# A change to a kernel

A Trainium2 kernel in raw Bass. Each change is traced through the code before it is run; then its result is given, and at the end why.

## The inputs

From the reference program:

~~~python
kernel_name = 'mk_recurrent_d1_jaxref_r8_50cd53'
~~~

The reference program's inputs, by name, type and shape:

~~~text
L0_attn_hidden_states: float32 [8, 512, 128]
L0_attn_Wq: float32 [256, 128]
L0_attn_bq: float32 [256]
L0_attn_Wk: float32 [256, 128]
L0_attn_bk: float32 [256]
L0_attn_Wv: float32 [256, 128]
L0_attn_bv: float32 [256]
L0_attn_Wo: float32 [128, 256]
L0_attn_bo: float32 [128]
L0_ffn_wq: float32 [128, 128]
L0_ffn_wk: float32 [128, 128]
L0_ffn_wv: float32 [128, 128]
L0_ffn_wp: float32 [128, 128]
L0_ffn_wo: float32 [128, 128]
L0_ffn_ln1_g: float32 [128]
L0_ffn_ln1_b: float32 [128]
L0_ffn_ln2_g: float32 [128]
L0_ffn_ln2_b: float32 [128]
L0_ffn_sel_w: float32 [128, 32]
L0_ffn_keys: float32 [32, 128, 128]
L0_ffn_values: float32 [32, 128, 128]
~~~

## The kernel

This version passes the check below. Parts that the changes do not touch are left out, as marked.

~~~python
from contextlib import ExitStack
import concourse.bass as bass
from concourse import mybir
F32 = mybir.dt.float32
FR = mybir.dt.float32r
U32 = mybir.dt.uint32
ALU = mybir.AluOpType
ACT = mybir.ActivationFunctionType
X = mybir.AxisListType.X
P = 128
B, S = 8, 512
T = S // P
H, HD = 16, 8
E, TOPK = 32, 4
NF = 59
RF = 2 * NF
RQ = RF + HD
RK = RQ + 1
QH = 4
NQ = H // QH
USLOTS = 3
PSLOTS = 8
EPS = 1e-5
HEAD_SCALE = float(HD) ** -0.5
MAIN_SCALE = float(P) ** -0.5
GUARD_AT = 6
SCORE_AT = 27
NT = H * T
TICKS = SCORE_AT + NT + 10
MAIN_GUARD, MAIN_ROW, MAIN_SCORE, MAIN_OUT = 0, 4, 11, 20
V_STATS1, V_MEAN1, V_NORM1, V_STATS2, V_MEAN2, V_NORM2 = 2, 3, 4, 5, 6, 7
PE_XN, ACT_XN, PE_Z, V_Z = 6, 7, 9, 10
PE_QK, ACT_QK, V_QK = 12, 13, 14
PE_Y, ACT_Y, V_VM0, PE_V, V_VM1, V_VHEAD = 16, 17, 17, 19, 20, 21
def position_constants():
# ... lines 36 to 50 left out
    at = f[:, None] * np.arange(S)[None, :]
# ... lines 52 to 54 left out
    return {
# ... lines 56 to 61 left out
        "c_iota": np.tile(np.arange(E, dtype=f32), (P, TOPK)),
    }
def build(nc, x, Wq, bq, Wk, bk, Wv, bv, Wo, bo, wq, wk, wv, wp, wo, ln1_g, ln1_b, ln2_g, ln2_b,
          sel_w, keys, values, c_span, c_cos, c_sin, c_key, c_ident, c_pick, c_iota, out):
    spill = nc.dram_tensor("spill", (4, P, S), F32, kind="Internal").ap()
    spill_w = nc.dram_tensor("spill_w", (2, P, 2 * RF), F32, kind="Internal").ap()
    spill_row = nc.dram_tensor("spill_row", (NQ, QH * T, P), F32, kind="Internal").ap()
    spill_main = nc.dram_tensor("spill_main", (T, P), F32, kind="Internal").ap()
    with ExitStack() as ctx:
        def sb(name, shape, dt=F32):
            return ctx.enter_context(nc.sbuf_tensor(name, shape, dt))
        def ps(name, shape, dt=F32):
            return ctx.enter_context(nc.psum_tensor(name, shape, dt))
        def sem(name):
            return ctx.enter_context(nc.semaphore(name))
# ... lines 77 to 85 left out
        prob = sb("prob", [P, PSLOTS, S])
# ... lines 87 to 92 left out
        wqF, wkF, wvF, woF = (sb(n, [P, P]) for n in ("wqF", "wkF", "wvF", "woF"))
        selF = sb("selF", [P, E])
        lnF = sb("lnF", [P, 4])
        keysF = sb("keysF", [P, E, P])
        valsF = sb("valsF", [P, E, P])
        cosT = sb("cosT", [RF, S])
        sinT = sb("sinT", [RF, S])
        pick32 = sb("pick32", [2 * E, E])
        pick = sb("pick", [2 * E, E], FR)
        iota = sb("iota", [P, TOPK, E])
        turn_w = sb("turn_w", [P, NQ, 2 * RF], FR)
# ... lines 104 to 120 left out
        u_hi = sb("u_hi", [P, USLOTS, QH, S], FR)
        u_lo = sb("u_lo", [P, USLOTS, QH, S], FR)
        w_hi, w_lo = u_lo[:, 0, 0, 0:2 * RF], u_lo[:, 0, 1, 0:2 * RF]
        q_hi, q_lo, k_hi, k_lo = (u_hi[:, USLOTS - 1, n, :] for n in range(4))
        k_hi4 = sb("k_hi4", [P, USLOTS, QH, S], FR)
        k_lo4 = sb("k_lo4", [P, USLOTS, QH, S], FR)
        rowmax = sb("rowmax", [P, 2, QH * T])
# ... lines 128 to 140 left out
        x2T = rot_a[:, 0, :]
# ... lines 142 to 145 left out
        topf = sb("topf", [P, T, 8])
        hit = attn[:, :, :, :].rearrange("p t h d -> p (t h d)").rearrange("p (t k e) -> p t k e", t=T, k=TOPK)
        gate = sb("gate", [P, T, E])
        gateT = u_hi[0:2 * E, 1, 1, :]
        hrelu, hgate = prob[:, 0:2, :], prob[:, 2:5, :]
        moeT = oT
        ps_turn = ps("ps_turn", [P, 2, S])
        ps_guard = ps("ps_guard", [P, 2, S])
        ps_score = ps("ps_score", [P, 2, S])
        ps_acc = ps("ps_acc", [P, 2, S])
        acc, mis = ps_acc[:, 0, :], ps_acc[:, 1, :]
        names = ("w_in x_in setup_pe setup_dve w_spilled w_turned dve_order xn_ready z_ready xnT_ps zT_ps xnT_ready "
                 "xfT_ready proj_ps proj_hi proj_done y_ready qk_spilled q_turned kq0 kq1 kq2 kq3 turn_ps rot_done "
                 "u_sum u_hi_done u_lo_done guard_ps max_done maxT_ps maxT_done row_out row_in score_ps exp_done pv_done "
                 "oT_done oTT_ps attn_done mg_ps mmax_done mmaxT_ps mmaxT_done mainrow_out mainrow_in main_done attnT_ps "
                 "attnT_ready wo_ps src2_ready z2T_ps vm_done x2T_ready logit_ps logit_ready esel_done gate_ready gateT_ps gateT_hi gateT_done "
                 "hid_ps relu_done gsel_ps hg_done moe_done moeT_ready moeTT_ps fvar_ready fvar_eps frstd_ready bvar_ready bvar_eps brstd_ready final_ready silu_in esig_done batch_done stored half_set x_free memset_done").split()
        s = {n: sem(n) for n in names}
        s_kq = [s[f"kq{i}"] for i in range(NQ)]
        per = dict(x_in=16, xn_ready=1, z_ready=1, xnT_ps=1, zT_ps=1, xnT_ready=1, xfT_ready=1,
                   proj_ps=6, proj_hi=2, proj_done=3, y_ready=1, qk_spilled=64, q_turned=16 * 12, kq=64,
                   turn_ps=2 * H, rot_done=2 * H, u_sum=H, u_hi_done=H, u_lo_done=H, guard_ps=NT, max_done=NT,
                   maxT_ps=NQ, maxT_done=NQ, row_in=16 * NQ, row_out=16 * NQ, mainrow_out=16, score_ps=NT + T, exp_done=NT + T, pv_done=NQ * T + T,
                   oT_done=NQ, oTT_ps=NQ, attn_done=NQ, mg_ps=T, mmax_done=T + 1, mmaxT_ps=1, mmaxT_done=1,
                   mainrow_in=16, main_done=1, attnT_ps=1, attnT_ready=1, wo_ps=1, src2_ready=1, z2T_ps=1,
                   x2T_ready=1, logit_ps=1, logit_ready=1, esel_done=1, gate_ready=1, gateT_ps=1, gateT_hi=1, gateT_done=1,
                   hid_ps=E, relu_done=E, gsel_ps=E, hg_done=E, moe_done=E, moeT_ready=1, moeTT_ps=1,
                   final_ready=1, fvar_ready=2, fvar_eps=2, frstd_ready=2, bvar_ready=1, bvar_eps=1, brstd_ready=1, vm_done=2, silu_in=1, esig_done=1, batch_done=1, stored=16, x_free=1)
        FLINK, NLINK = 2, 21
        NW = 30 * 16
        block = ctx.enter_context(nc.Block())
        def main_slot(jb):
            return jb
        def bank_of(n):
            return n % 2
        def pslot(n):
            return (n + T) % PSLOTS
        @block.sync
        def _(eng):
            def load(dst, src):
                eng.dma_start(dst, src).then_inc(s["w_in"], 16)
            eng.dma_start(xin[:, :, :], x[0].rearrange("(t p) d -> p t d", p=P)).then_inc(s["x_in"], 16)
# ... lines 188 to 201 left out
            load(cosT[:, :], c_cos)
            load(sinT[:, :], c_sin)
            load(key_table, c_key)
            load(pick32[:, :], c_pick)
            load(iota[:, :, :], c_iota.rearrange("p (k e) -> p k e", k=TOPK))
            load(keysF[:, :, :], keys.rearrange("e d h -> d e h"))
            load(valsF[:, :, :], values.rearrange("e h d -> h e d"))
            eng.wait_ge(s["setup_dve"], 6)
            eng.dma_start(spill_w[0], w_hi.bitcast(F32)).then_inc(s["w_spilled"], 16)
            eng.dma_start(spill_w[1], w_lo.bitcast(F32)).then_inc(s["w_spilled"], 16)
# ... lines 212 to 214 left out
                    src = spill_w[part].rearrange("(q g d) n -> g d q n", g=QH, d=HD)[g]
                    eng.dma_start(turn_w[32 * g + HD * r:32 * g + HD * (r + 1), :, :].bitcast(F32), src)\
                       .then_inc(s["w_turned"], 16)
            def front(b):
                def wait(name, k):
                    eng.wait_ge(s[name], b * per[name] + k)
                wait("proj_done", 2)
                for n, src in enumerate((q_hi, q_lo, k_hi, k_lo)):
                    eng.dma_start(spill[n], src.bitcast(F32)).then_inc(s["qk_spilled"], 16)
                wait("qk_spilled", 64)
                for g in range(QH):
                    for r, part in enumerate((0, 1, 0)):
                        src = spill[part].rearrange("(q g d) i -> g d q i", g=QH, d=HD)[g]
                        eng.dma_start(turn_q[32 * g + HD * r:32 * g + HD * (r + 1), :, :].bitcast(F32), src)\
                           .then_inc(s["q_turned"], 16)
                for q in range(USLOTS):
                    quad_rows(q)
            def quad_rows(q):
                for dst, part in ((u_hi, 0), (u_lo, 1), (k_hi4, 2), (k_lo4, 3)):
                    src = spill[part].rearrange("(q g d) i -> q d g i", g=QH, d=HD)[q]
                    eng.dma_start(dst[RF:RQ, q % USLOTS, :, :].bitcast(F32), src).then_inc(s_kq[q], 16)
            def batch(b, more):
                def wait(name, k):
                    eng.wait_ge(s[name], b * per[name] + k)
                def guard_row(q):
                    wait("maxT_done", q + 1)
                    eng.dma_start(spill_row[q], rowmaxT[:, q % 2, :].bitcast(F32)).then_inc(s["row_out"], 16)
                    wait("row_out", 16 * (q + 1))
                    eng.dma_start(u_hi[RQ:RK, q % USLOTS, :, :].bitcast(F32),
                                  spill_row[q].rearrange("(o g t) i -> o g (t i)", o=1, g=QH)).then_inc(s["row_in"], 16)
                if more:
                    wait("x_free", 1)
                    load_x(b + 1)
                wait("mmaxT_done", 1)
                eng.dma_start(spill_main, mainrowT[:, :].bitcast(F32)).then_inc(s["mainrow_out"], 16)
                wait("mainrow_out", 16)
                eng.dma_start(mainrow.bitcast(F32), spill_main.rearrange("(o t) i -> o (t i)", o=1))\
                    .then_inc(s["mainrow_in"], 16)
                guard_row(0)
                guard_row(1)
                wait("score_ps", T + 16 * (NQ - USLOTS))
                quad_rows(NQ - 1)
                guard_row(2)
                guard_row(3)
                if more:
                    front(b + 1)
                wait("batch_done", 2)
                eng.dma_start(out[b].rearrange("(t p) d -> p t d", p=P), res[:, :, :]).then_inc(s["stored"], 16)
            def load_x(b):
                eng.dma_start(xin[:, :, :], x[b].rearrange("(t p) d -> p t d", p=P)).then_inc(s["x_in"], 16)
            front(0)
            with eng.Fori(0, B - 1) as b:
                batch(b, True)
            batch(B - 1, False)
            eng.wait_ge(s["stored"], 16 * (B + 1))
        @block.tensor
        def _(eng):
            mm, tr = eng.matmul, eng.transpose
            eng.wait_ge(s["w_in"], NW)
            for c in range(2):
                tr(ps_turn[:, 0, c * P:(c + 1) * P], WoA[:, c * P:(c + 1) * P], ident[:, :])
# ... lines 276 to 295 left out
            def front(b, at):
                def wait(name, k):
                    eng.wait_ge(s[name], b * per[name] + k)
                def values_main(c):
                    for t in range(2 * c, 2 * c + 2):
                        tail = mm(ps_turn[:, 1 - c, (t % 2) * (P + 1):(t % 2 + 1) * (P + 1)],
                                  xnT[:, t * P:(t + 1) * P], wvo[:, :], start=t % 2 == 0, stop=t % 2 == 1,
                                  skip_group_check=True)
                    tail.then_inc(s["proj_ps"], 1)
                if at == PE_XN:
                    wait("xn_ready", 1)
                    for t in range(T):
                        tail = tr(ps_turn[:, 0, t * P:(t + 1) * P], xn[:, t, :], ident[:, :])
                    tail.then_inc(s["xnT_ps"], 1)
                if at == PE_Z:
                    wait("z_ready", 1)
                    for t in range(T):
                        tail = tr(ps_turn[:, 1, t * P:(t + 1) * P], zn[:, t, :], ident[:, :])
                    tail.then_inc(s["zT_ps"], 1)
                if at == PE_QK:
                    wait("xnT_ready", 1)
                    wait("xfT_ready", 1)
                    mm(ps_turn[:, 0, :], wqF[:, :], xfT[:, :], start=True, stop=True).then_inc(s["proj_ps"], 1)
                    mm(ps_turn[:, 1, :], wkF[:, :], xfT[:, :], start=True, stop=True).then_inc(s["proj_ps"], 1)
                if at == PE_Y:
                    wait("proj_done", 1)
                    mm(ps_turn[:, 0, :], wqk[:, :], xnT[:, :], start=True, stop=True).then_inc(s["proj_ps"], 1)
                    wait("proj_done", 2)
                    values_main(0)
                if at == PE_V:
                    wait("y_ready", 1)
                    values_main(1)
                    wait("vm_done", 1)
                    for t in range(T):
                        tail = mm(ps_turn[:, 1, t * P:(t + 1) * P], xfT[:, t * P:(t + 1) * P], wvF[:, :],
                                  start=t == 0, stop=t == T - 1, skip_group_check=True)
                    tail.then_inc(s["proj_ps"], 1)
            def batch(b, more):
                def wait(name, k):
                    eng.wait_ge(s[name], b * per[name] + k)
                for tick in range(TICKS):
# ... lines 337 to 383 left out
                    if 0 <= n < NT:
# ... lines 385 to 390 left out
                        ko = slice(jb * P, (jb + 1) * P)
                        o = ps_score[:, bank_of(n), :]
                        mm(o, k_hi4[0:RK, slot, g, ko], u_hi[0:RK, slot, g, :], start=True, stop=False)
                        mm(o, k_hi4[0:RK, slot, g, ko], u_lo[0:RK, slot, g, :], start=False, stop=False)
                        mm(o, k_lo4[0:RK, slot, g, ko], u_hi[0:RK, slot, g, :], start=False, stop=True)\
                            .then_inc(s["score_ps"], 1)
                    n = tick - GUARD_AT
                    if 0 <= n < NT:
# ... lines 399 to 402 left out
                        if n % 16 == 0:
                            eng.wait_ge(s_kq[q], b * per["kq"] + 64)
                        if n >= 2:
                            wait("max_done", n - 1)
# ... lines 407 to 454 left out
                for t in range(T):
                    tail = tr(mis[:, t * P:(t + 1) * P], zn[:, t, :], ident[:, :])
                tail.then_inc(s["z2T_ps"], 1)
                wait("x2T_ready", 1)
                for t in range(T):
                    tail = mm(acc[:, t * E:(t + 1) * E], x2T[:, t * P:(t + 1) * P], selF[:, :],
                              start=t == 0, stop=t == T - 1, skip_group_check=True)
                tail.then_inc(s["logit_ps"], 1)
                def hidden(e):
                    if e >= 2:
                        wait("relu_done", e - 1)
                    mm(ps_score[:, e % 2, :], keysF[:, e, :], x2T, start=True, stop=True)\
                        .then_inc(s["hid_ps"], 1)
                hidden(0)
                hidden(1)
                wait("gate_ready", 1)
                for t in range(T):
                    tail = tr(mis[0:E, t * P:(t + 1) * P], gate[:, t, :], ident[:, :])
                tail.then_inc(s["gateT_ps"], 1)
                wait("gateT_done", 1)
                for e in range(E + 2):
                    if more:
                        front(b + 1, e)
                    if e < E:
                        if e >= 2:
                            hidden(e)
                            wait("hg_done", e - 1)
                        mm(ps_guard[:, e % 2, :], pick[:, e:e + 1].to_broadcast([2 * E, P]), gateT[:, :],
                           start=True, stop=True).then_inc(s["gsel_ps"], 1)
                    if e >= 2:
                        f = e - 2
                        wait("hg_done", f + 1)
                        if f == 0:
                            wait("esel_done", 1)
                        mm(acc, valsF[:, f, :], hgate[:, f % 3, :], start=f == 0, stop=f == E - 1)\
                            .then_inc(s["moe_done"], 1)
                wait("moeT_ready", 1)
                for t in range(T):
# ... lines 493 to 500 left out
        def _(eng):
            V = eng
            def setup(ins):
                ins.then_inc(s["setup_dve"], 1)
            V.memset(k_hi4[96:P, :, :, :].bitcast(F32), 1.0).then_inc(s["memset_done"], 1)
            V.memset(k_lo4[96:P, :, :, :].bitcast(F32), 0.0).then_inc(s["memset_done"], 1)
            V.memset(u_lo[96:P, :, :, :].bitcast(F32), 0.0).then_inc(s["memset_done"], 1)
            V.memset(vhead[:, :, :], 1.0).then_inc(s["memset_done"], 1)
            V.memset(vmain[:, :, :], 1.0).then_inc(s["memset_done"], 1)
            V.memset(ones_row[:, :].bitcast(F32), 1.0).then_inc(s["memset_done"], 1)
            V.wait_ge(s["memset_done"], 6)
            V.wait_ge(s["w_in"], NW)
            V.wait_ge(s["setup_pe"], 1)
            setup(V.tensor_copy(WoT[:, :, :], ps_turn[:, 0, 0:2 * P].rearrange("p (c n) -> p c n", c=2)))
            setup(V.tensor_copy(w_hi, ps_turn[:, 1, 0:2 * RF]))
            setup(V.tensor_copy(k_hi4[0:RF, 0, 0, :], key_table))
            setup(V.tensor_copy(pick[:, :], pick32[:, :]))
            V.wait_ge(s["setup_dve"], 4)
            setup(V.tensor_tensor(w_lo, ps_turn[:, 1, 0:2 * RF], w_hi.bitcast(F32), ALU.subtract))
            setup(V.tensor_tensor(k_lo4[0:RF, 0, 0, :], key_table, k_hi4[0:RF, 0, 0, :].bitcast(F32),
# ... lines 521 to 536 left out
            def link(ins, fixed=False):
                links[0] += 1
                ins.then_inc(s["dve_order"], 1)
                eng.wait_ge(s["dve_order"], chain[0] + links[0])
                if fixed:
                    V.memset(carrier[:, :], 0.0)
            def norm_stats(src):
                for t in range(T):
                    i = V.bn_stats(stats[:, t, :], src[:, t, :])
                link(i, fixed=True)
            def norm_mean(ready):
                for t in range(T):
                    i = V.bn_aggr(mv[:, t, :], stats[:, t, :])
                i.then_inc(s[ready], 1)
            def norm_apply(dst, src, done):
                for t in range(T):
                    i = V.tensor_scalar(dst[:, t, :], src[:, t, :], mv[:, t, 0:1], rstd[:, t:t + 1],
                                        ALU.subtract, ALU.mult)
                i.then_inc(s[done], 1)
            def front(b, at):
                def wait(name, k):
                    eng.wait_ge(s[name], b * per[name] + k)
                def values_main(c):
                    wait("proj_ps", 4 + c)
                    pv = ps_turn[:, 1 - c, 0:2 * (P + 1)].rearrange("p (t n) -> p t n", t=2)
                    V.tensor_copy(vmain[:, 2 * c:2 * c + 2, 0:P], pv[:, :, 0:P])
                    return V.tensor_scalar(cmain[:, 2 * c:2 * c + 2], pv[:, :, P], bqbk[:, 0:1], None, ALU.add)\
                        .then_inc(s["vm_done"], 1)
                if at == V_STATS1:
                    wait("x_in", 16)
                    norm_stats(xin)
                if at == V_MEAN1:
                    norm_mean("fvar_ready")
                if at == V_NORM1:
                    wait("frstd_ready", 1)
                    norm_apply(xn, xin, "xn_ready")
                if at == V_STATS2:
                    wait("xn_ready", 1)
                    V.memset(carrier[:, :], 0.0)
                    norm_stats(xn)
                if at == V_MEAN2:
                    norm_mean("fvar_ready")
                if at == V_NORM2:
                    wait("frstd_ready", 2)
                    norm_apply(zn, xn, "z_ready")
                if at == V_Z:
                    wait("zT_ps", 1)
                    V.tensor_scalar(xfT[:, :], ps_turn[:, 1, :], lnF[:, 0:1], lnF[:, 1:2], ALU.mult, ALU.add)\
                        .then_inc(s["xfT_ready"], 1)
                if at == V_QK:
                    for n, (lo, hi) in enumerate(((q_lo, q_hi), (k_lo, k_hi))):
                        wait("proj_hi", n + 1)
                        V.tensor_tensor(lo, ps_turn[:, n, :], hi.bitcast(F32), ALU.subtract)\
                            .then_inc(s["proj_done"], 1)
                if at == V_VM0:
                    values_main(0)
                if at == V_VM1:
                    values_main(1)
                if at == V_VHEAD:
                    wait("proj_ps", 6)
                    V.tensor_copy(vhead[:, :, 0:H * (HD + 1)].rearrange("p t (h c) -> p t h c", h=H)[:, :, :, 0:HD],
                                  ps_turn[:, 1, :].rearrange("p (t h c) -> p t h c", t=T, h=H))\
                        .then_inc(s["proj_done"], 1)
            def batch(b, more):
                def wait(name, k):
                    eng.wait_ge(s[name], b * per[name] + k)
# ... lines 603 to 681 left out
                link(V.tensor_reduce(selx[:, :, :], hit[:, :, :, :].rearrange("p t k e -> p t e k"), X, ALU.add))
                V.tensor_tensor(gate[:, :, :], sel[:, :, :], selx[:, :, :], ALU.mult).then_inc(s["gate_ready"], 1)
                wait("gateT_hi", 1)
                V.tensor_tensor(gateT[E:2 * E, :], mis[0:E, :], gateT[0:E, :].bitcast(F32), ALU.subtract)\
                    .then_inc(s["gateT_done"], 1)
                for e in range(E):
                    if more:
                        front(b + 1, e)
                    wait("relu_done", e + 1)
                    wait("gsel_ps", e + 1)
                    if e >= 3:
                        wait("moe_done", e - 2)
                    V.tensor_tensor(hgate[:, e % 3, :], ps_guard[:, e % 2, :], hrelu[:, e % 2, :], ALU.mult)\
                        .then_inc(s["hg_done"], 1)
                tmp = attn[:, :, :, :].rearrange("p t h d -> p t (h d)")
                wait("moeTT_ps", 1)
                V.tensor_tensor(src2[:, :, :], mis.rearrange("p (t d) -> p t d", t=T), src2[:, :, :], ALU.add)\
                    .then_inc(s["final_ready"], 1)
                wait("final_ready", 1)
                V.tensor_scalar(tmp, src2[:, :, :], -87.0, None, ALU.max).then_inc(s["silu_in"], 1)
                link(V.tensor_tensor(src2[:, :, :], src2[:, :, :], smain[:, :, :], ALU.mult))
                wait("esig_done", 1)
# ... lines 704 to 708 left out
                assert not more or links[0] == NLINK, links[0]
            for at in range(E):
                front(0, at)
            assert links[0] == FLINK, links[0]
            with eng.Fori(0, B - 1) as b:
                batch(b, True)
            batch(B - 1, False)
        @block.scalar
        def _(eng):
            def front(b, at):
                def wait(name, k):
                    eng.wait_ge(s[name], b * per[name] + k)
                if at == ACT_XN:
                    wait("xnT_ps", 1)
                    eng.activation(xnT[:, :], ps_turn[:, 0, :], ACT.Copy).then_inc(s["xnT_ready"], 1)
                if at == ACT_QK:
                    for n, hi in enumerate((q_hi, k_hi)):
                        wait("proj_ps", n + 1)
                        eng.activation(hi, ps_turn[:, n, :], ACT.Copy).then_inc(s["proj_hi"], 1)
                if at == ACT_Y:
                    wait("proj_ps", 3)
                    eng.activation(yT[:, :], ps_turn[:, 0, :], ACT.Identity, bias=y_bias[:, 0:1])\
                        .then_inc(s["y_ready"], 1)
            def batch(b, more):
                def wait(name, k):
                    eng.wait_ge(s[name], b * per[name] + k)
                for tick in range(TICKS):
# ... lines 736 to 769 left out
                    if n >= 0 and n % 16 == 0 and n // 16 < NQ:
                        q = n // 16
                        wait("pv_done", T + T * (q + 1))
                        if q >= 1:
                            wait("oTT_ps", q)
                        eng.activation(oT[:, :], acc, ACT.Copy).then_inc(s["oT_done"], 1)
                wait("attnT_ps", 1)
                eng.activation(attnT[:, :], mis, ACT.Copy).then_inc(s["attnT_ready"], 1)
                wait("logit_ready", 1)
                eng.activation(sel[:, :, :], selx[:, :, :], ACT.Exp, scale=-1.0)\
                    .then_inc(s["esel_done"], 1)
                for e in range(E):
                    if e == 2:
                        wait("gateT_ps", 1)
                        eng.activation(gateT[0:E, :], mis[0:E, :], ACT.Copy).then_inc(s["gateT_hi"], 1)
                    if more:
                        front(b + 1, e)
                    wait("hid_ps", e + 1)
                    if e >= 2:
                        wait("hg_done", e - 1)
                    eng.activation(hrelu[:, e % 2, :], ps_score[:, e % 2, :], ACT.Relu).then_inc(s["relu_done"], 1)
                wait("moe_done", E)
                eng.activation(moeT[:, :], acc, ACT.Copy).then_inc(s["moeT_ready"], 1)
                wait("silu_in", 1)
                eng.activation(oT[:, :].rearrange("p (t d) -> p t d", t=T),
                               attn[:, :, :, :].rearrange("p t h d -> p t (h d)"), ACT.Exp, scale=-1.0)\
                    .then_inc(s["esig_done"], 1)
            for at in range(E):
                front(0, at)
            with eng.Fori(0, B - 1) as b:
                batch(b, True)
            batch(B - 1, False)
        @block.gpsimd
        def _(eng):
# ... lines 804 to 806 left out
            def root(b, side, n):
                def wait(name, k):
                    eng.wait_ge(s[name], b * per[name] + k)
                wait(side + "var_ready", n)
                eng.tensor_tensor(var_eps[:, :], mv[:, :, 1], eps[:, :], ALU.add).then_inc(s[side + "var_eps"], 1)
                wait(side + "var_eps", n)
                eng.tensor_tensor(rstd[:, :], var_eps[:, :], minus_half[:, :], ALU.pow)\
                   .then_inc(s[side + "rstd_ready"], 1)
            def batch(b, more):
                def wait(name, k):
                    eng.wait_ge(s[name], b * per[name] + k)
                def add(h):
                    wait("rot_done", 2 * h + 2)
                    eng.tensor_tensor(rot_a[0:RF, h % 2, :], rot_a[0:RF, h % 2, :], rot_b[0:RF, h % 2, :], ALU.add)\
                       .then_inc(s["u_sum"], 1)
                def low(h):
                    q = h // QH
                    wait("u_hi_done", h + 1)
                    if q >= USLOTS:
                        wait("score_ps", T + 16 * (q - USLOTS + 1))
                    eng.tensor_tensor(u_lo[0:RF, q % USLOTS, h % QH, :], rot_a[0:RF, h % 2, :],
                                      u_hi[0:RF, q % USLOTS, h % QH, :].bitcast(F32), ALU.subtract)\
                       .then_inc(s["u_lo_done"], 1)
                add(0)
                for h in range(H):
                    if h + 1 < H:
                        add(h + 1)
                    low(h)
                root(b, "b", 1)
                if more:
                    root(b + 1, "f", 1)
                    root(b + 1, "f", 2)
            root(0, "f", 1)
            root(0, "f", 2)
            with eng.Fori(0, B - 1) as b:
                batch(b, True)
            batch(B - 1, False)
_INS = ['L0_attn_hidden_states', 'L0_attn_Wq', 'L0_attn_bq', 'L0_attn_Wk', 'L0_attn_bk', 'L0_attn_Wv', 'L0_attn_bv',
        'L0_attn_Wo', 'L0_attn_bo', 'L0_ffn_wq', 'L0_ffn_wk', 'L0_ffn_wv', 'L0_ffn_wp', 'L0_ffn_wo', 'L0_ffn_ln1_g',
        'L0_ffn_ln1_b', 'L0_ffn_ln2_g', 'L0_ffn_ln2_b', 'L0_ffn_sel_w', 'L0_ffn_keys', 'L0_ffn_values']
_CONSTS = ["c_span", "c_cos", "c_sin", "c_key", "c_ident", "c_pick", "c_iota"]
def kernel(**inputs):
# ... lines 849 to 855 left out
    for name in _INS + _CONSTS:
        a = _np.ascontiguousarray(inputs[name] if name in inputs else tables[name])
        arrays[f"in_{name}_dram"] = a
        args.append(nc.dram_tensor(f"in_{name}_dram", a.shape, _mybir.dt.from_np(a.dtype), kind="ExternalInput").ap())
    args.append(nc.dram_tensor("out_0_dram", (B, S, P), F32, kind="ExternalOutput").ap())
# ... lines 861 to 864 left out
~~~

## The check

Each version is built for the chip and then run in the instruction-level simulator with its race detector on. The run must end, and the outputs must be finite and agree with the reference within bounds. A version can fail by a data race, a semaphore race, a deadlock, NaN or inf, wrong values, a read of memory that it has not written, or a refusal by the build. The simulator fills memory that was never written with NaN and refuses most reads of bytes that still belong to an earlier tile. The race detector takes semaphore waits and drains, with what follows from them, as order. Queue order serves between TensorE's matmuls and transposes, except in the row-tile case below; on another engine it does not order a compute instruction's write after an earlier compute instruction's read, whatever the distance. It also counts as data races, when nothing orders them, two engines on one PSUM bank and 32-partition quadrant, reads included; two matmuls from different row tiles of one tiling mode into one bank and quadrant; and two Pool instructions in which different Q7 cores both read or both write the same 16 partitions, the cores being counted from each operand's start partition. A wait on an engine's compute instruction covers its earlier compute instructions. Most reads of SBUF or PSUM bytes last written under another tensor's name are refused, padding included.

## Change 1, to the kernel above

~~~diff
--- before.py
+++ after.py
@@ -18,6 +18,8 @@
 RK = RQ + 1
 QH = 4
 NQ = H // QH
+CE = S // P
+NC = E // CE
 USLOTS = 3
 PSLOTS = 8
 EPS = 1e-5
@@ -29,6 +31,7 @@
 TICKS = SCORE_AT + NT + 10
 MAIN_GUARD, MAIN_ROW, MAIN_SCORE, MAIN_OUT = 0, 4, 11, 20
 V_STATS1, V_MEAN1, V_NORM1, V_STATS2, V_MEAN2, V_NORM2 = 2, 3, 4, 5, 6, 7
+LAG = 3
 PE_XN, ACT_XN, PE_Z, V_Z = 6, 7, 9, 10
 PE_QK, ACT_QK, V_QK = 12, 13, 14
 PE_Y, ACT_Y, V_VM0, PE_V, V_VM1, V_VHEAD = 16, 17, 17, 19, 20, 21
@@ -65,6 +68,8 @@
           sel_w, keys, values, c_span, c_cos, c_sin, c_key, c_ident, c_pick, c_iota, out):
     spill = nc.dram_tensor("spill", (4, P, S), F32, kind="Internal").ap()
     spill_w = nc.dram_tensor("spill_w", (2, P, 2 * RF), F32, kind="Internal").ap()
+    low_keys = nc.dram_tensor("low_keys", (P, NC, S), F32, kind="Internal").ap()
+    low_vals = nc.dram_tensor("low_vals", (P, NC, S), F32, kind="Internal").ap()
     spill_row = nc.dram_tensor("spill_row", (NQ, QH * T, P), F32, kind="Internal").ap()
     spill_main = nc.dram_tensor("spill_main", (T, P), F32, kind="Internal").ap()
     with ExitStack() as ctx:
@@ -93,11 +98,10 @@
         wqF, wkF, wvF, woF = (sb(n, [P, P]) for n in ("wqF", "wkF", "wvF", "woF"))
         selF = sb("selF", [P, E])
         lnF = sb("lnF", [P, 4])
-        keysF = sb("keysF", [P, E, P])
-        valsF = sb("valsF", [P, E, P])
+        keys_hi = sb("keys_hi", [P, E, P], FR)
+        vals_hi = sb("vals_hi", [P, E, P], FR)
         cosT = sb("cosT", [RF, S])
         sinT = sb("sinT", [RF, S])
-        pick32 = sb("pick32", [2 * E, E])
         pick = sb("pick", [2 * E, E], FR)
         iota = sb("iota", [P, TOPK, E])
         turn_w = sb("turn_w", [P, NQ, 2 * RF], FR)
@@ -121,6 +125,13 @@
         u_hi = sb("u_hi", [P, USLOTS, QH, S], FR)
         u_lo = sb("u_lo", [P, USLOTS, QH, S], FR)
         w_hi, w_lo = u_lo[:, 0, 0, 0:2 * RF], u_lo[:, 0, 1, 0:2 * RF]
+        def keys_lo(e):
+            c, o = e // CE, e % CE * P
+            return u_lo[:, 1 + c // QH, c % QH, o:o + P]
+        def vals_lo(e):
+            return u_lo[:, 0, e // CE % QH, e % CE * P:(e % CE + 1) * P]
+        vals_low_stage = u_hi[:, 0:2, :, :].rearrange("p u g i -> p (u g) i")
+        keys_low_stage = u_lo[:, 1:3, :, :].rearrange("p u g i -> p (u g) i")
         q_hi, q_lo, k_hi, k_lo = (u_hi[:, USLOTS - 1, n, :] for n in range(4))
         k_hi4 = sb("k_hi4", [P, USLOTS, QH, S], FR)
         k_lo4 = sb("k_lo4", [P, USLOTS, QH, S], FR)
@@ -146,8 +157,12 @@
         topf = sb("topf", [P, T, 8])
         hit = attn[:, :, :, :].rearrange("p t h d -> p (t h d)").rearrange("p (t k e) -> p t k e", t=T, k=TOPK)
         gate = sb("gate", [P, T, E])
-        gateT = u_hi[0:2 * E, 1, 1, :]
-        hrelu, hgate = prob[:, 0:2, :], prob[:, 2:5, :]
+        pick32 = gate[0:2 * E, 0, :]
+        gateT = sb("gateT", [2 * E, S], FR)
+        hid = prob[:, 0:3, :]
+        hid_hi = (u_hi[:, 0, 0, :], u_hi[:, 0, 1, :], u_hi[:, 1, 0, :])
+        hid_lo = (u_hi[:, 0, 2, :], u_hi[:, 0, 3, :], u_hi[:, 1, 1, :])
+        x2_hi, x2_lo = u_hi[:, 1, 2, :], u_hi[:, 1, 3, :]
         moeT = oT
         ps_turn = ps("ps_turn", [P, 2, S])
         ps_guard = ps("ps_guard", [P, 2, S])
@@ -158,7 +173,7 @@
                  "xfT_ready proj_ps proj_hi proj_done y_ready qk_spilled q_turned kq0 kq1 kq2 kq3 turn_ps rot_done "
                  "u_sum u_hi_done u_lo_done guard_ps max_done maxT_ps maxT_done row_out row_in score_ps exp_done pv_done "
                  "oT_done oTT_ps attn_done mg_ps mmax_done mmaxT_ps mmaxT_done mainrow_out mainrow_in main_done attnT_ps "
-                 "attnT_ready wo_ps src2_ready z2T_ps vm_done x2T_ready logit_ps logit_ready esel_done gate_ready gateT_ps gateT_hi gateT_done "
+                 "attnT_ready wo_ps src2_ready z2T_ps vm_done x2T_ready x2_hi_done x2_lo_done hid_hi_done hid_lo_done keys_in vals_in weights_hi weights_lo low_spilled keys_lo_in vals_lo_in logit_ps logit_ready esel_done gate_ready gateT_ps gateT_hi gateT_done "
                  "hid_ps relu_done gsel_ps hg_done moe_done moeT_ready moeTT_ps fvar_ready fvar_eps frstd_ready bvar_ready bvar_eps brstd_ready final_ready silu_in esig_done batch_done stored half_set x_free memset_done").split()
         s = {n: sem(n) for n in names}
         s_kq = [s[f"kq{i}"] for i in range(NQ)]
@@ -168,11 +183,11 @@
                    maxT_ps=NQ, maxT_done=NQ, row_in=16 * NQ, row_out=16 * NQ, mainrow_out=16, score_ps=NT + T, exp_done=NT + T, pv_done=NQ * T + T,
                    oT_done=NQ, oTT_ps=NQ, attn_done=NQ, mg_ps=T, mmax_done=T + 1, mmaxT_ps=1, mmaxT_done=1,
                    mainrow_in=16, main_done=1, attnT_ps=1, attnT_ready=1, wo_ps=1, src2_ready=1, z2T_ps=1,
-                   x2T_ready=1, logit_ps=1, logit_ready=1, esel_done=1, gate_ready=1, gateT_ps=1, gateT_hi=1, gateT_done=1,
+                   x2T_ready=1, x2_hi_done=1, x2_lo_done=1, hid_hi_done=E, hid_lo_done=E, keys_lo_in=32, vals_lo_in=16 * (1 + NC - QH), logit_ps=1, logit_ready=1, esel_done=1, gate_ready=1, gateT_ps=1, gateT_hi=1, gateT_done=1,
                    hid_ps=E, relu_done=E, gsel_ps=E, hg_done=E, moe_done=E, moeT_ready=1, moeTT_ps=1,
                    final_ready=1, fvar_ready=2, fvar_eps=2, frstd_ready=2, bvar_ready=1, bvar_eps=1, brstd_ready=1, vm_done=2, silu_in=1, esig_done=1, batch_done=1, stored=16, x_free=1)
         FLINK, NLINK = 2, 21
-        NW = 30 * 16
+        NW = 28 * 16
         block = ctx.enter_context(nc.Block())
         def main_slot(jb):
             return jb
@@ -202,10 +217,10 @@
             load(cosT[:, :], c_cos)
             load(sinT[:, :], c_sin)
             load(key_table, c_key)
-            load(pick32[:, :], c_pick)
+            load(pick32, c_pick)
             load(iota[:, :, :], c_iota.rearrange("p (k e) -> p k e", k=TOPK))
-            load(keysF[:, :, :], keys.rearrange("e d h -> d e h"))
-            load(valsF[:, :, :], values.rearrange("e h d -> h e d"))
+            eng.dma_start(prob[:, :, :].rearrange("p c (e h) -> p (c e) h", h=P), keys.rearrange("e d h -> d e h"))\
+                .then_inc(s["keys_in"], 16)
             eng.wait_ge(s["setup_dve"], 6)
             eng.dma_start(spill_w[0], w_hi.bitcast(F32)).then_inc(s["w_spilled"], 16)
             eng.dma_start(spill_w[1], w_lo.bitcast(F32)).then_inc(s["w_spilled"], 16)
@@ -215,9 +230,15 @@
                     src = spill_w[part].rearrange("(q g d) n -> g d q n", g=QH, d=HD)[g]
                     eng.dma_start(turn_w[32 * g + HD * r:32 * g + HD * (r + 1), :, :].bitcast(F32), src)\
                        .then_inc(s["w_turned"], 16)
-            def front(b):
+            def load_vals_lo(b, c):
+                eng.wait_ge(s["moe_done"], b * per["moe_done"] + CE * (c - QH + 1))
+                eng.dma_start(u_lo[:, 0, c % QH, :].bitcast(F32), low_vals[:, c, :]).then_inc(s["vals_lo_in"], 16)
+            def front(b, beside):
                 def wait(name, k):
                     eng.wait_ge(s[name], b * per[name] + k)
+                if beside:
+                    load_vals_lo(b - 1, QH)
+                    load_vals_lo(b - 1, QH + 1)
                 wait("proj_done", 2)
                 for n, src in enumerate((q_hi, q_lo, k_hi, k_lo)):
                     eng.dma_start(spill[n], src.bitcast(F32)).then_inc(s["qk_spilled"], 16)
@@ -227,10 +248,19 @@
                         src = spill[part].rearrange("(q g d) i -> g d q i", g=QH, d=HD)[g]
                         eng.dma_start(turn_q[32 * g + HD * r:32 * g + HD * (r + 1), :, :].bitcast(F32), src)\
                            .then_inc(s["q_turned"], 16)
+                if beside:
+                    load_vals_lo(b - 1, QH + 2)
                 for q in range(USLOTS):
-                    quad_rows(q)
-            def quad_rows(q):
-                for dst, part in ((u_hi, 0), (u_lo, 1), (k_hi4, 2), (k_lo4, 3)):
+                    quad_rows(q, ((k_hi4, 2), (k_lo4, 3)))
+                if beside:
+                    load_vals_lo(b - 1, QH + 3)
+                    eng.wait_ge(s["moe_done"], b * per["moe_done"])
+                else:
+                    eng.wait_ge(s["low_spilled"], 32)
+                for q in range(USLOTS):
+                    quad_rows(q, ((u_hi, 0), (u_lo, 1)))
+            def quad_rows(q, parts):
+                for dst, part in parts:
                     src = spill[part].rearrange("(q g d) i -> q d g i", g=QH, d=HD)[q]
                     eng.dma_start(dst[RF:RQ, q % USLOTS, :, :].bitcast(F32), src).then_inc(s_kq[q], 16)
             def batch(b, more):
@@ -253,16 +283,33 @@
                 guard_row(0)
                 guard_row(1)
                 wait("score_ps", T + 16 * (NQ - USLOTS))
-                quad_rows(NQ - 1)
+                quad_rows(NQ - 1, ((u_hi, 0), (u_lo, 1), (k_hi4, 2), (k_lo4, 3)))
                 guard_row(2)
-                guard_row(3)
+                for u in range(2):
+                    wait("score_ps", T + 16 * (u + 2))
+                    eng.dma_start(u_lo[:, 1 + u, :, :].bitcast(F32), low_keys[:, QH * u:QH * u + QH, :])\
+                        .then_inc(s["keys_lo_in"], 16)
+                    if u == 0:
+                        guard_row(3)
+                wait("score_ps", T + NT)
+                eng.dma_start(u_lo[:, 0, :, :].bitcast(F32), low_vals[:, 0:QH, :]).then_inc(s["vals_lo_in"], 16)
                 if more:
-                    front(b + 1)
+                    front(b + 1, True)
+                else:
+                    for c in range(QH, NC):
+                        load_vals_lo(b, c)
                 wait("batch_done", 2)
                 eng.dma_start(out[b].rearrange("(t p) d -> p t d", p=P), res[:, :, :]).then_inc(s["stored"], 16)
             def load_x(b):
                 eng.dma_start(xin[:, :, :], x[b].rearrange("(t p) d -> p t d", p=P)).then_inc(s["x_in"], 16)
-            front(0)
+            for c in range(NC):
+                eng.wait_ge(s["weights_lo"], c + 1)
+                eng.dma_start(prob[:, c, :].rearrange("p (e h) -> p e h", h=P),
+                              values[CE * c:CE * c + CE].rearrange("e h d -> h e d")).then_inc(s["vals_in"], 16)
+            eng.dma_start(low_keys, keys_low_stage.bitcast(F32)).then_inc(s["low_spilled"], 16)
+            eng.wait_ge(s["weights_lo"], 2 * NC)
+            eng.dma_start(low_vals, vals_low_stage.bitcast(F32)).then_inc(s["low_spilled"], 16)
+            front(0, False)
             with eng.Fori(0, B - 1) as b:
                 batch(b, True)
             batch(B - 1, False)
@@ -391,7 +438,7 @@
                         ko = slice(jb * P, (jb + 1) * P)
                         o = ps_score[:, bank_of(n), :]
                         mm(o, k_hi4[0:RK, slot, g, ko], u_hi[0:RK, slot, g, :], start=True, stop=False)
-                        mm(o, k_hi4[0:RK, slot, g, ko], u_lo[0:RK, slot, g, :], start=False, stop=False)
+                        mm(o, k_hi4[0:RQ, slot, g, ko], u_lo[0:RQ, slot, g, :], start=False, stop=False)
                         mm(o, k_lo4[0:RK, slot, g, ko], u_hi[0:RK, slot, g, :], start=False, stop=True)\
                             .then_inc(s["score_ps"], 1)
                     n = tick - GUARD_AT
@@ -463,8 +510,15 @@
                 def hidden(e):
                     if e >= 2:
                         wait("relu_done", e - 1)
-                    mm(ps_score[:, e % 2, :], keysF[:, e, :], x2T, start=True, stop=True)\
-                        .then_inc(s["hid_ps"], 1)
+                    if e % (E // 2) == 0:
+                        wait("keys_lo_in", 16 * (1 + e // (E // 2)))
+                    o = ps_score[:, e % 2, :]
+                    mm(o, keys_hi[:, e, :], x2_hi, start=True, stop=False)
+                    mm(o, keys_lo(e), x2_hi, start=False, stop=False)
+                    if e == 0:
+                        wait("x2_lo_done", 1)
+                    mm(o, keys_hi[:, e, :], x2_lo, start=False, stop=True).then_inc(s["hid_ps"], 1)
+                wait("x2_hi_done", 1)
                 hidden(0)
                 hidden(1)
                 wait("gate_ready", 1)
@@ -472,7 +526,7 @@
                     tail = tr(mis[0:E, t * P:(t + 1) * P], gate[:, t, :], ident[:, :])
                 tail.then_inc(s["gateT_ps"], 1)
                 wait("gateT_done", 1)
-                for e in range(E + 2):
+                for e in range(E + LAG):
                     if more:
                         front(b + 1, e)
                     if e < E:
@@ -481,12 +535,17 @@
                             wait("hg_done", e - 1)
                         mm(ps_guard[:, e % 2, :], pick[:, e:e + 1].to_broadcast([2 * E, P]), gateT[:, :],
                            start=True, stop=True).then_inc(s["gsel_ps"], 1)
-                    if e >= 2:
-                        f = e - 2
-                        wait("hg_done", f + 1)
+                    if e >= LAG:
+                        f = e - LAG
+                        if f % CE == 0 and (f == 0 or f >= QH * CE):
+                            wait("vals_lo_in", 16 * (1 if f == 0 else f // CE - QH + 2))
+                        wait("hid_hi_done", f + 1)
                         if f == 0:
-                            wait("esel_done", 1)
-                        mm(acc, valsF[:, f, :], hgate[:, f % 3, :], start=f == 0, stop=f == E - 1)\
+                            wait("logit_ready", 1)
+                        mm(acc, vals_hi[:, f, :], hid_hi[f % 3], start=f == 0, stop=False)
+                        mm(acc, vals_lo(f), hid_hi[f % 3], start=False, stop=False)
+                        wait("hid_lo_done", f + 1)
+                        mm(acc, vals_hi[:, f, :], hid_lo[f % 3], start=False, stop=f == E - 1)\
                             .then_inc(s["moe_done"], 1)
                 wait("moeT_ready", 1)
                 for t in range(T):
@@ -504,17 +563,16 @@
                 ins.then_inc(s["setup_dve"], 1)
             V.memset(k_hi4[96:P, :, :, :].bitcast(F32), 1.0).then_inc(s["memset_done"], 1)
             V.memset(k_lo4[96:P, :, :, :].bitcast(F32), 0.0).then_inc(s["memset_done"], 1)
-            V.memset(u_lo[96:P, :, :, :].bitcast(F32), 0.0).then_inc(s["memset_done"], 1)
             V.memset(vhead[:, :, :], 1.0).then_inc(s["memset_done"], 1)
             V.memset(vmain[:, :, :], 1.0).then_inc(s["memset_done"], 1)
             V.memset(ones_row[:, :].bitcast(F32), 1.0).then_inc(s["memset_done"], 1)
-            V.wait_ge(s["memset_done"], 6)
+            V.wait_ge(s["memset_done"], 5)
             V.wait_ge(s["w_in"], NW)
             V.wait_ge(s["setup_pe"], 1)
             setup(V.tensor_copy(WoT[:, :, :], ps_turn[:, 0, 0:2 * P].rearrange("p (c n) -> p c n", c=2)))
             setup(V.tensor_copy(w_hi, ps_turn[:, 1, 0:2 * RF]))
             setup(V.tensor_copy(k_hi4[0:RF, 0, 0, :], key_table))
-            setup(V.tensor_copy(pick[:, :], pick32[:, :]))
+            setup(V.tensor_copy(pick[:, :], pick32))
             V.wait_ge(s["setup_dve"], 4)
             setup(V.tensor_tensor(w_lo, ps_turn[:, 1, 0:2 * RF], w_hi.bitcast(F32), ALU.subtract))
             setup(V.tensor_tensor(k_lo4[0:RF, 0, 0, :], key_table, k_hi4[0:RF, 0, 0, :].bitcast(F32),
@@ -689,9 +747,7 @@
                         front(b + 1, e)
                     wait("relu_done", e + 1)
                     wait("gsel_ps", e + 1)
-                    if e >= 3:
-                        wait("moe_done", e - 2)
-                    V.tensor_tensor(hgate[:, e % 3, :], ps_guard[:, e % 2, :], hrelu[:, e % 2, :], ALU.mult)\
+                    V.tensor_tensor(hid[:, e % 3, :], ps_guard[:, e % 2, :], hid[:, e % 3, :], ALU.mult)\
                         .then_inc(s["hg_done"], 1)
                 tmp = attn[:, :, :, :].rearrange("p t h d -> p t (h d)")
                 wait("moeTT_ps", 1)
@@ -709,6 +765,19 @@
                 assert not more or links[0] == NLINK, links[0]
             for at in range(E):
                 front(0, at)
+                if at == V_NORM2:
+                    for c in range(NC):
+                        V.wait_ge(s["weights_hi"], c + 1)
+                        e = slice(CE * c, CE * c + CE)
+                        V.tensor_tensor(keys_low_stage[:, c, :], prob[:, c, :],
+                                        keys_hi[:, e, :].bitcast(F32).rearrange("p e h -> p (e h)"), ALU.subtract)\
+                            .then_inc(s["weights_lo"], 1)
+                    for c in range(NC):
+                        V.wait_ge(s["weights_hi"], NC + c + 1)
+                        e = slice(CE * c, CE * c + CE)
+                        V.tensor_tensor(vals_low_stage[:, c, :], prob[:, c, :],
+                                        vals_hi[:, e, :].bitcast(F32).rearrange("p e h -> p (e h)"), ALU.subtract)\
+                            .then_inc(s["weights_lo"], 1)
             assert links[0] == FLINK, links[0]
             with eng.Fori(0, B - 1) as b:
                 batch(b, True)
@@ -775,25 +844,42 @@
                         eng.activation(oT[:, :], acc, ACT.Copy).then_inc(s["oT_done"], 1)
                 wait("attnT_ps", 1)
                 eng.activation(attnT[:, :], mis, ACT.Copy).then_inc(s["attnT_ready"], 1)
+                wait("x2T_ready", 1)
+                eng.activation(x2_hi, x2T, ACT.Copy).then_inc(s["x2_hi_done"], 1)
                 wait("logit_ready", 1)
                 eng.activation(sel[:, :, :], selx[:, :, :], ACT.Exp, scale=-1.0)\
                     .then_inc(s["esel_done"], 1)
-                for e in range(E):
+                for e in range(E + 1):
                     if e == 2:
                         wait("gateT_ps", 1)
                         eng.activation(gateT[0:E, :], mis[0:E, :], ACT.Copy).then_inc(s["gateT_hi"], 1)
                     if more:
                         front(b + 1, e)
-                    wait("hid_ps", e + 1)
-                    if e >= 2:
-                        wait("hg_done", e - 1)
-                    eng.activation(hrelu[:, e % 2, :], ps_score[:, e % 2, :], ACT.Relu).then_inc(s["relu_done"], 1)
+                    if e < E:
+                        wait("hid_ps", e + 1)
+                        if e >= 3:
+                            wait("hid_lo_done", e - 2)
+                        eng.activation(hid[:, e % 3, :], ps_score[:, e % 2, :], ACT.Relu).then_inc(s["relu_done"], 1)
+                    if e >= 1:
+                        f = e - 1
+                        wait("hg_done", f + 1)
+                        if f >= 3:
+                            wait("moe_done", f - 2)
+                        eng.activation(hid_hi[f % 3], hid[:, f % 3, :], ACT.Copy).then_inc(s["hid_hi_done"], 1)
                 wait("moe_done", E)
                 eng.activation(moeT[:, :], acc, ACT.Copy).then_inc(s["moeT_ready"], 1)
                 wait("silu_in", 1)
                 eng.activation(oT[:, :].rearrange("p (t d) -> p t d", t=T),
                                attn[:, :, :, :].rearrange("p t h d -> p t (h d)"), ACT.Exp, scale=-1.0)\
                     .then_inc(s["esig_done"], 1)
+            eng.wait_ge(s["keys_in"], 16)
+            for c in range(NC):
+                eng.activation(keys_hi[:, CE * c:CE * c + CE, :].rearrange("p e h -> p (e h)"), prob[:, c, :], ACT.Copy)\
+                    .then_inc(s["weights_hi"], 1)
+            for c in range(NC):
+                eng.wait_ge(s["vals_in"], 16 * (c + 1))
+                eng.activation(vals_hi[:, CE * c:CE * c + CE, :].rearrange("p e h -> p (e h)"),
+                               prob[:, c, :], ACT.Copy).then_inc(s["weights_hi"], 1)
             for at in range(E):
                 front(0, at)
             with eng.Fori(0, B - 1) as b:
@@ -833,9 +919,18 @@
                         add(h + 1)
                     low(h)
                 root(b, "b", 1)
-                if more:
-                    root(b + 1, "f", 1)
-                    root(b + 1, "f", 2)
+                wait("x2_hi_done", 1)
+                eng.tensor_tensor(x2_lo, x2T, x2_hi.bitcast(F32), ALU.subtract).then_inc(s["x2_lo_done"], 1)
+                for e in range(E):
+                    if more and e == V_MEAN1:
+                        root(b + 1, "f", 1)
+                    if more and e == V_MEAN2:
+                        root(b + 1, "f", 2)
+                    wait("hid_hi_done", e + 1)
+                    if e >= 3:
+                        wait("moe_done", e - 2)
+                    eng.tensor_tensor(hid_lo[e % 3], hid[:, e % 3, :], hid_hi[e % 3].bitcast(F32), ALU.subtract)\
+                       .then_inc(s["hid_lo_done"], 1)
             root(0, "f", 1)
             root(0, "f", 2)
             with eng.Fori(0, B - 1) as b:
~~~

### Trace

1. Hunks in order.
   - Constants: `CE`=4, `NC`=8, `LAG`=3.
   - DRAM: `low_keys` and `low_vals` are added.
   - SBUF: `keysF`/`valsF` become `keys_hi`/`vals_hi` (same size, FR). `pick32` becomes a view of `gate`, `gateT` its own [64, 512] tensor. `keys_lo`/`vals_lo` are views of `u_lo`. `hid` is three slots of `prob`; `hid_hi`, `hid_lo`, `x2_hi`, `x2_lo` are views of `u_hi` slots 0 and 1.
   - Semaphores: `x2_hi_done`, `x2_lo_done`, `hid_hi_done`, `hid_lo_done`, `keys_in`, `vals_in`, `weights_hi`, `weights_lo`, `low_spilled`, `keys_lo_in`, `vals_lo_in`. `NW` drops to 28*16.
   - Sync: keys and values are staged through `prob`, low parts spilled and reloaded; `front` is split.
   - TensorE: `u_lo` is read to `RQ` rows; three matmuls per hidden and output expert; output lag of 3.
   - VectorE: one memset is removed; in-place gating; weight residues.
   - ScalarE: `x2_hi`, `hid_hi`, weight high parts; the loop now runs `E + 1` trips.
   - Pool: `x2_lo`, `hid_lo`, and roots moved inside an expert loop.

2. `NW`: the loads of `keysF` and `valsF` no longer increment `w_in`, so 30-2=28 loads. Keys now use `keys_in`. The five remaining `memset_done` increments match `V.wait_ge(s["memset_done"], 5)`.

3. Is `u_lo` row 126 read unwritten? RF=118, RQ=126, RK=127. The changed matmul stops at `u_lo[0:RQ`. Rows 0..117 come from Pool's `low`, rows 118..125 from `quad_rows`. The removed zero row contributed zero, so the sum keeps its value.

4. Startup cycle? ScalarE waits `keys_in`, makes eight `weights_hi`, then waits `vals_in` 16*(c+1). Sync issues values chunk c after `weights_lo` c+1. VectorE makes `weights_lo` c+1 from `weights_hi` c+1, after `V_NORM2`. Chunk 0: key high, key residue, values load, value high; no edge runs back. Chunk 7 is the same. `prob[:, c, :]` is overwritten only after its residue, whose wait also covers ScalarE's read.

5. Are the low spills ordered before their staging bytes are rewritten? The low spill of values reads `u_hi` slots 0 and 1. Only sync waits `low_spilled` 32, before its `u_hi`/`u_lo` `quad_rows`. The `q_turned` DMAs are issued before that wait, and the Trainium skill's DMA page says completion is not FIFO per issuing engine. Head 0's write into `u_hi` slot 0 may therefore be unordered with the spill. Its instruction and waits are in left-out lines of `batch`, so this stays a possibility only.

6. Reload counts. `per["vals_lo_in"]`=16*(1+8-4)=80: one load of four chunks plus four single ones. Output f=0 waits 16, f=16 waits 32, f=28 waits 80. `load_vals_lo(b, 4)` waits `moe_done` 4, when outputs 0..3 have released chunk slot 0; c=7 waits 16. For keys, `u_lo` slot 1 is filled after `score_ps` T+32 and slot 2 after T+48, when quads 1 and 2 have been scored. Expert 0 waits 16 and expert 16 waits 32. These agree.

7. Next, the expert handshake, from the first trip of batch 0. TensorE issues `hidden(0)` and `hidden(1)` after `x2_hi_done`; `hidden(0)` also needs `x2_lo_done`, which Pool gives from `x2_hi_done`. Both `hid_ps` increments arrive, value 2. TensorE then transposes `gate`, increments `gateT_ps`, and stops at `wait("gateT_done", 1)`, before the loop that issues any `gsel_ps`.

8. Who gives `gateT_done`? VectorE, after `wait("gateT_hi", 1)`. Who gives `gateT_hi`? Only ScalarE, under `if e == 2:`. So ScalarE must get through trips e=0 and e=1 first.
   - e=0: `hid_ps` 1 is met; relu 0 runs, `relu_done`=1; `if e >= 1` is skipped.
   - e=1: `hid_ps` 2 is met; relu 1 runs, `relu_done`=2. Then f=0 and `wait("hg_done", f + 1)` asks for `hg_done` 1.

9. Can `hg_done` reach 1 here? Its only increment is VectorE's `hid` multiply in the expert loop. VectorE reaches that loop only after `wait("gateT_hi", 1)`, and then needs `gsel_ps` 1. TensorE gives `gsel_ps` only after `gateT_done` 1, which also follows `gateT_hi`. The chain is: ScalarE e=1 waits `hg_done` 1; VectorE waits `gateT_hi` 1; `gateT_hi` sits at the top of ScalarE's e=2. ScalarE cannot pass its own wait: the PSUM page calls its queue strict FIFO, and a program wait precedes the later trip. The cycle closes.

10. Could the old loop have had the same cycle? It waited `hg_done` e-1 only for e>=2, after the `gateT_hi` block at the top of e=2, so the copy came before the first such wait. The new copy of f=e-1 moves the first `hg_done` wait into e=1, one trip before the block. No `front` call alters this: `front` at e=0 or e=1 does nothing on ScalarE (`ACT_XN`=7 is its first).

11. Steady state, apart from that: at e=10 ScalarE's relu waits `hid_lo_done` 8, and Pool's `hid_lo` for expert 7 waits `moe_done` 5. TensorE outputs f=4 at its trip 7, so these are satisfiable. The last trip, e=32, only copies f=31. TensorE's 35 trips reach f=31 at e=34. The reuse distances of three hold.

12. Operands: Pool's new subtractions read and write only SBUF, legal for an engine barred from PSUM. `gateT` adds 2 KiB per partition, and `pick32`'s own tensor goes away.

13. Forecast: the cycle in step 9 lies wholly in printed lines, is met in the first batch on every schedule, and stops ScalarE, VectorE and TensorE, with Pool waiting on `hid_hi_done` and sync on `moe_done`. The possible spill race of step 5 comes earlier in the program but depends on left-out lines, so it ranks below. The run is expected to hang at the first expert gating.

Verdict before the run: it deadlocks (chance of passing: 3 in 100).

### Result

The version failed with a semaphore race.

~~~text
SemaphoreRace: Activation (I-4226) waits for semaphore $159 vals_in >= 16, which can be met by SP (I-99) (incremented it to 16) and also by SP (I-107) (incremented it to 80): on hardware the wait may pass after either.
~~~

## Trying a fix

The message pairs ScalarE's first `vals_in` wait, for 16, with two sync loads: chunk 0's, reaching 16, and chunk 4's, reaching 80. Sync holds load c only by `weights_lo` c+1; the first eight such increments come from key residues, needing no values. Five loads can therefore be in flight before chunk 0 lands, and their increments mix. The new chunked staging set this off. Each load must follow the preceding load's full count; waiting at the issuer fixes every later pair. The reloads on `vals_lo_in` repeat the slip: chunks 4 and 5 need only `moe_done` 4 and 8, before output 16 waits for 32; `keys_lo_in`, which has two loads without a wait between them, may as well. Separately, step 9's cycle stands behind the race; copying `gateT` at e=1 breaks it.

~~~diff
--- before.py
+++ after.py
@@ -233,4 +233,5 @@
             def load_vals_lo(b, c):
                 eng.wait_ge(s["moe_done"], b * per["moe_done"] + CE * (c - QH + 1))
+                eng.wait_ge(s["vals_lo_in"], b * per["vals_lo_in"] + 16 * (c - QH + 1))
                 eng.dma_start(u_lo[:, 0, c % QH, :].bitcast(F32), low_vals[:, c, :]).then_inc(s["vals_lo_in"], 16)
             def front(b, beside):
@@ -288,4 +289,6 @@
                 for u in range(2):
                     wait("score_ps", T + 16 * (u + 2))
+                    if u > 0:
+                        wait("keys_lo_in", 16 * u)
                     eng.dma_start(u_lo[:, 1 + u, :, :].bitcast(F32), low_keys[:, QH * u:QH * u + QH, :])\
                         .then_inc(s["keys_lo_in"], 16)
@@ -305,4 +308,6 @@
             for c in range(NC):
                 eng.wait_ge(s["weights_lo"], c + 1)
+                if c > 0:
+                    eng.wait_ge(s["vals_in"], 16 * c)
                 eng.dma_start(prob[:, c, :].rearrange("p (e h) -> p e h", h=P),
                               values[CE * c:CE * c + CE].rearrange("e h d -> h e d")).then_inc(s["vals_in"], 16)
@@ -851,5 +856,5 @@
                     .then_inc(s["esel_done"], 1)
                 for e in range(E + 1):
-                    if e == 2:
+                    if e == 1:
                         wait("gateT_ps", 1)
                         eng.activation(gateT[0:E, :], mis[0:E, :], ACT.Copy).then_inc(s["gateT_hi"], 1)
~~~

Every later increment of the three semaphores now follows the increments that an earlier wait counts. The new waits look only at loads already issued, so they add no cycle. At e=1 the `gateT` copy needs `gateT_ps`, which needs no relu, and it precedes the first `hg_done` wait. No space is added. Left-out readers of `u_lo`, or aliases of the staging bytes, could still bring a second fault; otherwise a pass is likelier than not. Chance of passing: 72 in 100.

The patched version passed the check.

The run confirms the patched version as a whole; it was not run on a chip. The waits cure the fault: a later load on `vals_in`, and within a batch on `keys_lo_in` or `vals_lo_in`, is issued only after the earlier full count. The try's "must" is too strict, since a load ordered after the wait that does not count it would be safe as well. Its words "without a wait between them" are also wrong: the second `keys_lo_in` load already came after waits in `guard_row(3)` and on `score_ps`. The new waits on `vals_in` give up overlap among those loads. For chunk 4 the new `vals_lo_in` wait adds nothing, since `moe_done` 4 already follows output 0's wait for 16. No run tested the `gateT` move or the reload waits alone.

## Why change 1 failed

The rule for a wait that counts DMA increments, as here, is that an increment that the wait did not count is safe only when it is ordered after the wait or after the increments counted. The Trainium skill's DMA page gives the reason: DMAs are not ordered by their queue, and with two in flight on one semaphore the increments of one can fill the count meant for the other. Before the change keys and values were loaded on `w_in`, which the printed waits take only at the total `NW`, so no partial count had to name a load.

A chip could be harmed too: the DMA page reports stale data seen on trn2 from this pattern, and here ScalarE could copy a chunk of `prob` before its values have landed.

The trace in hindsight. Step 4 stopped short. It ran the `vals_in` handshake only for a cycle ("no edge runs back") and did not ask which loads could meet each partial count. Step 5 even quoted that DMA completion is not FIFO, but applied it to the spill.

Step 6 ("These agree") has the same gap for `vals_lo_in` and `keys_lo_in`: matching totals do not show which load a partial count names.

The deadlock of steps 8 to 10 follows from the printed lines, but it comes later, in the first batch, after the startup wait, so step 13's forecast named the wrong fault. The deadlock itself was not run. The patched version does not have it: the `gateT_hi` copy now precedes the `hg_done` wait in trip e=1. Step 5's spill race is not shown by any printed line, and the patched version passed with those lines unchanged.

To carry over. When a wait asks for part of what a semaphore will receive from DMAs, check that every increment it does not count is ordered after the wait or after the increments it counts; otherwise the count does not identify which work has finished. Loads that are waited for only at their common total need no order among themselves.
